# A change to a kernel

A Trainium2 kernel in Tile for eight cores. Each change is traced through the code before it is run; then its result is given, and at the end why.

## The inputs

From the reference program:

~~~python
kernel_name = 'mk_flamingo_gated_d1_seqx_r4_d8b72b'
~~~

The reference program's inputs, by name, type and shape, before any split over the cores:

~~~text
x: bfloat16 [8, 512, 256]
ctx_1024: bfloat16 [8, 1024, 256]
g_xattn: bfloat16 [1]
g_ffn: bfloat16 [1]
L0_xattn_cos: bfloat16 [1024, 32]
L0_xattn_sin: bfloat16 [1024, 32]
L0_xattn_ln_lat_g: bfloat16 [256]
L0_xattn_ln_lat_b: bfloat16 [256]
L0_xattn_ln_ctx_g: bfloat16 [256]
L0_xattn_ln_ctx_b: bfloat16 [256]
L0_xattn_Wq: bfloat16 [256, 1024]
L0_xattn_Wkv: bfloat16 [256, 2048]
L0_xattn_Wo: bfloat16 [1024, 256]
L0_xattn_bo: bfloat16 [256]
L0_ffn_router_w: bfloat16 [64, 256]
L0_ffn_correction_bias: bfloat16 [64]
L0_ffn_up_w: bfloat16 [64, 256, 128]
L0_ffn_down_w: bfloat16 [64, 128, 256]
L0_ffn_shared_up_w: bfloat16 [256, 512]
L0_ffn_shared_down_w: bfloat16 [512, 256]
~~~

## The kernel

This version passes the check below.

~~~python
from contextlib import ExitStack
import concourse.bass as bass
import concourse.tile as tile
from concourse import mybir
from concourse.masks import make_identity
F32 = mybir.dt.float32
BF = mybir.dt.bfloat16
ACT = mybir.ActivationFunctionType
ALU = mybir.AluOpType
AX = mybir.AxisListType
PSUM = bass.MemoryType.PSUM
DRAM = bass.MemoryType.DRAM
CLIP = 11.0
E_LO = 2.789468092868925e-10
EPS = 1e-5
def input_shard_spec():
    b = ("core_a", "core_b", "hbm")
    return {"x": (b, None, None), "ctx_1024": (b, None, None)}
def kernel(tc, ins, outs):
    nc = tc.nc
    V, S, G, T, SY = nc.vector, nc.scalar, nc.gpsimd, nc.tensor, nc.sync
    out = outs[0]
    def after(ins_, dep):
        tc.add_manual_dep(ins_.ins, dep.ins.name,
                          mybir.DependencyInfo(mybir.DependencyClass.Sync, mybir.DependencyReason.DATA),
                          reason="pace the load")
    es = ExitStack()
    con = es.enter_context(tc.tile_pool(name="con", bufs=1))
    pp = es.enter_context(tc.tile_pool(name="pp", bufs=2, space=PSUM))
    dr = es.enter_context(tc.tile_pool(name="dr", bufs=1, space=DRAM))
    eb = ExitStack()
    pb = eb.enter_context(tc.tile_pool(name="pb", bufs=1, side="right"))
    wb = eb.enter_context(tc.tile_pool(name="wb", bufs=2, side="right"))
    ea = ExitStack()
    pa = ea.enter_context(tc.tile_pool(name="pa", bufs=1))
    wa = ea.enter_context(tc.tile_pool(name="wa", bufs=2))
    idf = con.tile([128, 128], F32, name="idf")
    idb = con.tile([128, 128], BF, name="idb")
    make_identity(nc, idf[:])
    G.tensor_copy(idb[:], idf[:])
    mhalf = con.tile([128, 4], F32, name="mhalf")
    V.memset(mhalf[:], -0.5)
    warm = con.tile([128, 2], F32, name="warm")
    S.activation(warm[:], mhalf[:, 0:2], ACT.Exp)
    kT = pb.tile([128, 8, 1024], BF, name="kT")
    zw = kT[:, 0, 0:512]
    V.memset(zw, 0.0)
    sgn = con.tile([128, 1], F32, name="sgn")
    for r in range(4):
        V.memset(sgn[r * 32:(r + 1) * 32, :], -1.0 if r % 2 == 0 else 1.0)
    ctx = pa.tile([128, 8, 256], BF, name="ctx")
    x = pa.tile([128, 4, 256], BF, name="x")
    wkv = pa.tile([128, 2, 2048], BF, name="wkv")
    wq = pa.tile([128, 2, 1024], BF, name="wq")
    wo = con.tile([128, 8, 256], BF, name="wo")
    cs = pa.tile([128, 2, 8, 32], BF, name="cs")
    lnp = pa.tile([128, 4, 2], BF, name="lnp")
    gts = con.tile([128, 2], BF, name="gts")
    bo = pa.tile([128, 256], BF, name="bo")
    rw = con.tile([64, 256], BF, name="rw")
    cbias = con.tile([128, 64], BF, name="cbias")
    upw = con.tile([128, 64, 2, 128], BF, name="upw")
    dnw = con.tile([128, 64, 256], BF, name="dnw")
    suw = con.tile([128, 2, 512], BF, name="suw")
    sdw = con.tile([128, 4, 256], BF, name="sdw")
    cin = ins["ctx_1024"][0, :, :].rearrange("(p i) d -> p i d", i=8)
    for c in range(4):
        SY.dma_start(out=ctx[:, 2 * c:2 * c + 2, :], in_=cin[:, 2 * c:2 * c + 2, :])
    S.dma_start(out=cs[:, 0], in_=ins["L0_xattn_cos"][:, :].rearrange("(p i) d -> p i d", i=8))
    S.dma_start(out=cs[:, 1], in_=ins["L0_xattn_sin"][:, :].rearrange("(p i) d -> p i d", i=8))
    S.dma_start(out=x[:], in_=ins["x"][0, :, :].rearrange("(p i) d -> p i d", i=4))
    for j, nm in enumerate(("ln_ctx_g", "ln_ctx_b", "ln_lat_g", "ln_lat_b")):
        G.dma_start(out=lnp[:, j, :], in_=ins["L0_xattn_" + nm][:].rearrange("(p h) -> p h", h=2))
    wkvv = ins["L0_xattn_Wkv"][:, :].rearrange("(p h) c -> p h c", h=2)
    wqv = ins["L0_xattn_Wq"][:, :].rearrange("(p h) c -> p h c", h=2)
    SY.dma_start(out=wkv[:, :, 0:512], in_=wkvv[:, :, 0:512])
    SY.dma_start(out=wq[:, :, 0:512], in_=wqv[:, :, 0:512])
    SY.dma_start(out=wkv[:, :, 1024:1536], in_=wkvv[:, :, 1024:1536])
    SY.dma_start(out=wkv[:, :, 512:1024], in_=wkvv[:, :, 512:1024])
    SY.dma_start(out=wkv[:, :, 1536:2048], in_=wkvv[:, :, 1536:2048])
    SY.dma_start(out=wq[:, :, 512:1024], in_=wqv[:, :, 512:1024])
    SY.dma_start(out=gts[:, 0:1], in_=ins["g_xattn"][None, :].to_broadcast([128, 1]))
    SY.dma_start(out=gts[:, 1:2], in_=ins["g_ffn"][None, :].to_broadcast([128, 1]))
    SY.dma_start(out=bo[:], in_=ins["L0_xattn_bo"][None, :].to_broadcast([128, 256]))
    def late_loads():
        SY.dma_start(out=cbias[:], in_=ins["L0_ffn_correction_bias"][None, :].to_broadcast([128, 64]))
        SY.dma_start(out=rw[:], in_=ins["L0_ffn_router_w"][:, :])
        SY.dma_start(out=wo[:], in_=ins["L0_xattn_Wo"][:, :].rearrange("(k p) c -> p k c", p=128))
        SY.dma_start(out=suw[:], in_=ins["L0_ffn_shared_up_w"][:, :].rearrange("(p h) c -> p h c", h=2))
        SY.dma_start(out=sdw[:], in_=ins["L0_ffn_shared_down_w"][:, :].rearrange("(k p) c -> p k c", p=128))
    def load_experts(c, dep):
        e0 = c * 8
        a = G.dma_start(out=upw[:, e0:e0 + 8],
                        in_=ins["L0_ffn_up_w"][e0:e0 + 8].rearrange("e (p h) c -> p e h c", h=2))
        b = G.dma_start(out=dnw[:, e0:e0 + 8], in_=ins["L0_ffn_down_w"][e0:e0 + 8].rearrange("e p c -> p e c"))
        after(a, dep)
        after(b, dep)
    from concourse.mybir import EngineType as ET
    es.enter_context(tc.manual_schedule(engines={ET.PE, ET.Activation, ET.DVE}))
    def ln_stats(pool, src, tiles, nm):
        n = len(tiles)
        st = pool.tile([128, n, 6], F32, name=nm + "st")
        mv = pool.tile([128, n, 2], F32, name=nm + "mv")
        for k, i in enumerate(tiles):
            V.bn_stats(st[:, k, :], src[:, i, :])
        for k in range(n):
            V.bn_aggr(mv[:, k, :], st[:, k, :])
        return mv
    ln32 = pa.tile([128, 4, 2], F32, name="ln32")
    chat = pa.tile([128, 8, 256], BF, name="chat")
    ctxT = pa.tile([128, 2, 1024], BF, name="ctxT")
    latT = pa.tile([128, 2, 512], BF, name="latT")
    cs4 = pa.tile([128, 2, 8, 4, 32], BF, name="cs4")
    for c in range(2):
        for r in range(4):
            S.copy(cs4[:, c, :, r, :], cs[:, c])
    csT = pa.tile([128, 2, 1024], BF, name="csT")
    def cs_half(c, half):
        pt = pp.tile([128, 512], BF, name="pt", tag="gen")
        for i in range(4):
            T.transpose(pt[:, i * 128:(i + 1) * 128], cs4[:, c, half * 4 + i].rearrange("p r d -> p (r d)"), idb[:])
        dst = csT[:, c, half * 512:(half + 1) * 512]
        if c == 0:
            S.copy(dst, pt[:])
        else:
            V.tensor_scalar(dst, pt[:], sgn[:, 0:1], None, ALU.mult)
    lst = {}
    def stats(q):
        mv = ln_stats(pa, ctx, (2 * q, 2 * q + 1), f"c{q}")
        ve = pa.tile([128, 2], F32, name=f"cve{q}")
        V.tensor_scalar(ve[:], mv[:, :, 1], EPS, None, ALU.add)
        rs = pa.tile([128, 2], F32, name=f"crs{q}")
        G.tensor_tensor(rs[:], ve[:], mhalf[:, 0:2], ALU.pow)
        lst[q] = (mv, rs)
    def hat(q):
        mv, rs = lst[q]
        for k in range(2):
            i = 2 * q + k
            V.tensor_scalar(chat[:, i, :], ctx[:, i, :], mv[:, k, 0:1], rs[:, k:k + 1], ALU.subtract, ALU.mult)
    def ctx_tr(q):
        pt = pp.tile([128, 2, 256], BF, name="pt", tag="gen")
        for h in range(2):
            for k in range(2):
                T.transpose(pt[:, h, k * 128:(k + 1) * 128], chat[:, 2 * q + k, h::2], idb[:])
        for h in range(2):
            S.activation(ctxT[:, h, q * 256:(q + 1) * 256], pt[:, h, :], ACT.Identity,
                         bias=ln32[:, 1, h:h + 1], scale=ln32[:, 0, h:h + 1])
    xst = {}
    def x_stats():
        mv = ln_stats(pa, x, range(4), "x")
        ve = pa.tile([128, 4], F32, name="xve")
        V.tensor_scalar(ve[:], mv[:, :, 1], 1.0 + EPS, EPS * EPS, ALU.mult, ALU.add)
        rs = pa.tile([128, 4], F32, name="xrs")
        G.tensor_tensor(rs[:], ve[:], mhalf[:], ALU.pow)
        xst[0] = (mv, rs)
    xhat = pa.tile([128, 4, 256], BF, name="xhat")
    def x_hat():
        mv, rs = xst[0]
        for i in range(4):
            V.tensor_scalar(xhat[:, i, :], x[:, i, :], mv[:, i, 0:1], rs[:, i:i + 1], ALU.subtract, ALU.mult)
    def lat_half(h):
        pt = pp.tile([128, 512], BF, name="pt", tag="gen")
        for i in range(4):
            T.transpose(pt[:, i * 128:(i + 1) * 128], xhat[:, i, h::2], idb[:])
        if h == 0:
            S.activation(latT[:, h, :], pt[:], ACT.Identity, bias=ln32[:, 3, h:h + 1], scale=ln32[:, 2, h:h + 1])
        else:
            V.tensor_scalar(latT[:, h, :], pt[:], ln32[:, 2, h:h + 1], ln32[:, 3, h:h + 1], ALU.mult, ALU.add)
    th = con.tile([128, 2], F32, name="th")
    vv = pb.tile([128, 8, 16, 65], BF, name="vv")
    G.memset(vv[:, :, :, 64:65], 1.0)
    qT = pb.tile([128, 8, 512], BF, name="qT")
    attnT = [con.tile([128, 8, 256], BF, name=f"attnT{i}") for i in range(2)]
    rot = [0]
    def ptile(nm):
        rot[0] += 1
        if rot[0] % 3 == 0:
            return pp.tile([128, 512], F32, name=nm, tag="y", bufs=1)
        return pp.tile([128, 512], F32, name=nm, tag="gen")
    def vpiece(c, st):
        pv = ptile("pv")
        for h in range(2):
            T.matmul(pv[:], ctxT[:, h, st * 128:(st + 1) * 128], wkv[:, h, 1024 + c * 512:1024 + (c + 1) * 512],
                     start=(h == 0), stop=(h == 1))
        dst = vv[:, st, c * 8:(c + 1) * 8, 0:64]
        s_ = pv[:].rearrange("p (a b) -> p a b", b=64)
        if st % 2 == 0:
            S.copy(dst, s_)
        else:
            V.tensor_copy(dst, s_)
    krs = {}
    def kpiece(p, c):
        if c == 0:
            krs[p] = wa.tile([128, 1024], BF, name="kr")
        kr = krs[p]
        pk = ptile("pk")
        for h in range(2):
            T.matmul(pk[:], wkv[:, h, p * 128:(p + 1) * 128], ctxT[:, h, c * 512:(c + 1) * 512],
                     start=(h == 0), stop=(h == 1))
        S.copy(kr[:, c * 512:(c + 1) * 512], pk[:])
        if c == 1:
            ks = wa.tile([128, 1024], BF, name="ks")
            krs[p] = (kr, ks)
            for b in range(4):
                o = b ^ 1
                (SY if b % 2 == 0 else G).dma_start(out=ks[b * 32:(b + 1) * 32, :], in_=kr[o * 32:(o + 1) * 32, :])
    def qpiece(p, hf):
        pq = ptile("pq") if hf == 0 else pp.tile([128, 512], F32, name="pq", tag="gen")
        n0 = hf * 256
        for h in range(2):
            T.matmul(pq[:, 0:256], wq[:, h, p * 128:(p + 1) * 128], latT[:, h, n0:n0 + 256], start=(h == 0), stop=(h == 1))
        V.tensor_copy(qT[:, p, n0:n0 + 256], pq[:, 0:256])
    def rope1(p):
        t1 = wa.tile([128, 1024], BF, name="t1")
        dep = V.tensor_tensor(t1[:], krs[p][0][:], csT[:, 0, :], ALU.mult)
        if p >= 2:
            load_experts(p - 2, dep)
        krs[p] = (t1, krs[p][1])
    def rope2(p):
        t1, ks = krs[p]
        t2 = wa.tile([128, 1024], BF, name="t2")
        V.tensor_tensor(t2[:], ks[:], csT[:, 1, :], ALU.mult)
        krs[p] = (t1, t2)
    def rope3(p):
        t1, t2 = krs.pop(p)
        V.tensor_tensor(kT[:, p, :], t1[:], t2[:], ALU.add)
    sc_, pe_, pc_, av_, at_ = {}, {}, {}, {}, {}
    def dec(g):
        return g // 32, (g // 4) % 8, g % 4
    def qk(g):
        hf, p, u = dec(g)
        sc = pp.tile([128, 2, 2, 256], F32, name="sc", tag="sc")
        for s2 in range(2):
            st = 2 * u + s2
            for hh in range(2):
                a = hh * 64
                T.matmul(sc[:, hh, s2, :], kT[a:a + 64, p, st * 128:(st + 1) * 128],
                         qT[a:a + 64, p, hf * 256:hf * 256 + 256], start=True, stop=True)
        pe = wb.tile([128, 2, 2, 256], BF, name="pe", bufs=3)
        S.activation(pe[:], sc[:], ACT.Exp, bias=-CLIP, scale=0.125)
        pe_[g] = pe
    def clip(g):
        pc = wb.tile([128, 2, 2, 256], BF, name="pc", bufs=4)
        V.tensor_scalar(pc[:], pe_.pop(g)[:], 1.0, E_LO, ALU.min, ALU.max)
        pc_[g] = pc
    def avm(g):
        hf, p, u = dec(g)
        if u == 0:
            av_[0] = pp.tile([128, 2, 2, 65], F32, name="av", tag="av", bufs=1)
        av, pc = av_[0], pc_.pop(g)
        for s2 in range(2):
            for hh in range(2):
                for nt in range(2):
                    T.matmul(av[:, hh, nt, :], pc[:, hh, s2, nt * 128:(nt + 1) * 128],
                             vv[:, 2 * u + s2, 2 * p + hh, :], start=(u + s2 + hh + nt == 0),
                             stop=(u == 3 and s2 == 1), skip_group_check=True)
        if u == 3:
            rc = wb.tile([128, 2, 2, 1], F32, name="rc")
            V.reciprocal(rc[:], av[:, :, :, 64:65])
            attn = wb.tile([128, 2, 2, 64], BF, name="attn")
            V.tensor_tensor(attn[:].rearrange("p n h d -> p h n d"), av[:, :, :, 0:64],
                            rc[:].to_broadcast([128, 2, 2, 64]), ALU.mult)
            at_[g] = attn
    def fin(g):
        hf, p, u = dec(g)
        attn = at_.pop(g)
        pt = pp.tile([128, 256], BF, name="pta", tag="gen")
        for nt in range(2):
            T.transpose(pt[:, nt * 128:(nt + 1) * 128], attn[:, nt].rearrange("p h d -> p (h d)"), idb[:])
        V.tensor_copy(attnT[hf][:, p, :], pt[:])
    def spin(n):
        pz = pp.tile([128, 512], F32, name="pz", tag="av", bufs=1)
        for _ in range(n):
            T.matmul(pz[:], zw[:, 0:128], zw, start=True, stop=True)
    spin(9)
    S.copy(ln32[:, 0:2], lnp[:, 0:2])
    stats(0)
    stats(1)
    hat(0)
    ctx_tr(0)
    cs_half(0, 0)
    spin(1)
    stats(2)
    hat(1)
    ctx_tr(1)
    cs_half(0, 1)
    kpiece(0, 0)
    stats(3)
    hat(2)
    spin(1)
    ctx_tr(2)
    hat(3)
    ctx_tr(3)
    spin(2)
    kpiece(0, 1)
    x_stats()
    S.copy(ln32[:, 2:4], lnp[:, 2:4])
    x_hat()
    cs_half(1, 0)
    cs_half(1, 1)
    rope1(0)
    lat_half(0)
    lat_half(1)
    qpiece(0, 0)
    kpiece(1, 0)
    kpiece(1, 1)
    rope2(0)
    rope3(0)
    vpiece(0, 0)
    vpiece(0, 1)
    late_loads()
    S.activation(th[:], gts[:], ACT.Tanh)
    xb = con.tile([128, 4, 256], F32, name="xb")
    def make_xb():
        tbo = pa.tile([128, 256], F32, name="tbo")
        V.tensor_scalar(tbo[:], bo[:], th[:, 0:1], None, ALU.mult)
        dep = V.tensor_tensor(xb[:], x[:], tbo[:].unsqueeze(1).to_broadcast([128, 4, 256]), ALU.add)
        load_experts(6, dep)
        load_experts(7, dep)
    fills = {}
    def put(slot, *fs):
        fills.setdefault(slot, []).extend(fs)
    lates = {}
    def late(slot, *fs):
        lates.setdefault(slot, []).extend(fs)
    put(0, lambda: vpiece(0, 2))
    late(0, lambda: rope1(1))
    late(1, lambda: rope2(1))
    late(2, lambda: rope3(1))
    put(1, lambda: vpiece(0, 3), lambda: kpiece(2, 0))
    put(2, lambda: vpiece(0, 4), lambda: kpiece(2, 1), lambda: qpiece(1, 0))
    late(3, lambda: rope1(2))
    late(5, lambda: rope2(2))
    late(6, lambda: rope3(2))
    put(3, lambda: vpiece(0, 5))
    put(4, lambda: vpiece(0, 6))
    put(5, lambda: vpiece(0, 7), lambda: qpiece(2, 0))
    for p in range(3, 8):
        put(4 * p - 9, lambda p=p: kpiece(p, 0))
        put(4 * p - 8, lambda p=p: kpiece(p, 1))
        put(4 * p - 6, lambda p=p: qpiece(p, 0))
        late(4 * p - 7, lambda p=p: rope1(p))
        late(4 * p - 5, lambda p=p: rope2(p))
        late(4 * p - 4, lambda p=p: rope3(p))
    for i, s0 in enumerate((6, 9, 10, 13, 14, 17, 18, 18)):
        put(s0, lambda i=i: vpiece(1, i))
    for p in range(8):
        put(21 + p + p // 2, lambda p=p: qpiece(p, 1))
    late(27, make_xb)
    x1 = con.tile([128, 4, 256], F32, name="x1")
    rT = con.tile([128, 2, 64], F32, name="rT")
    xTb = [con.tile([128, 2, 256], BF, name=f"xTb{i}") for i in range(2)]
    cBs = {}
    def trans(hf, pool, pf):
        if hf == 0:
            rwf = pf.tile([64, 256], F32, name="rwf")
            V.tensor_copy(rwf[:], rw[:])
            pt = pp.tile([128, 2, 64], F32, name="ptr", tag="gen")
            for h in range(2):
                T.transpose(pt[:, h, :], rwf[:, h::2], idf[0:64, 0:64])
            V.tensor_copy(rT[:], pt[:])
        mv1 = pf.tile([128, 2, 2], F32, name=f"mv1{hf}")
        st1 = pf.tile([128, 2, 6], F32, name=f"st1{hf}")
        vt = pf.tile([128, 2], F32, name=f"vt{hf}")
        frs = pf.tile([128, 2], F32, name=f"frs{hf}")
        po = [None, None]
        def wo_(nt):
            po[nt] = pp.tile([128, 256], F32, name="po", tag="gen")
            for k in range(8):
                T.matmul(po[nt][:], attnT[hf][:, k, nt * 128:(nt + 1) * 128], wo[:, k, :], start=(k == 0), stop=(k == 7))
        def x1_(nt):
            V.scalar_tensor_tensor(x1[:, 2 * hf + nt, :], po[nt][:], th[:, 0:1], xb[:, 2 * hf + nt, :], ALU.mult, ALU.add)
        def bn_(nt):
            V.bn_stats(st1[:, nt, :], x1[:, 2 * hf + nt, :])
        wo_(0)
        yield
        x1_(0)
        wo_(1)
        yield
        bn_(0)
        x1_(1)
        yield
        V.bn_aggr(mv1[:, 0, :], st1[:, 0, :])
        bn_(1)
        V.bn_aggr(mv1[:, 1, :], st1[:, 1, :])
        V.tensor_scalar(vt[:], mv1[:, :, 1], EPS, None, ALU.add)
        G.tensor_tensor(frs[:], vt[:], mhalf[:, 0:2], ALU.pow)
        yield
        yield
        xn = pf.tile([128, 2, 256], F32, name="xn", tag="xn")
        for i in range(2):
            V.tensor_scalar(xn[:, i, :], x1[:, 2 * hf + i, :], mv1[:, i, 0:1], frs[:, i:i + 1],
                            ALU.subtract, ALU.mult)
        yield
        yield
        xTf = pf.tile([128, 2, 256], F32, name="xTf", tag="xTf")
        pt = pp.tile([128, 2, 256], F32, name="ptf", tag="gen")
        for h in range(2):
            for i in range(2):
                T.transpose(pt[:, h, i * 128:(i + 1) * 128], xn[:, i, h::2], idf[:])
        yield
        S.copy(xTf[:], pt[:])
        V.tensor_copy(xTb[hf][:], pt[:])
        yield
        yield
        plg = pp.tile([128, 2, 64], F32, name="plg", tag="gen")
        for i in range(2):
            for h in range(2):
                T.matmul(plg[:, i, :], xTf[:, h, i * 128:(i + 1) * 128], rT[:, h, :], start=(h == 0), stop=(h == 1))
        tl = lambda n, *sh, dt=F32: pf.tile([128, *sh], dt, name=n, tag="r_" + n)
        sco = tl("sco", 2, 64)
        S.activation(sco[:], plg[:], ACT.Exp, scale=-1.0)
        yield
        sfc = tl("sfc", 2, 64)
        V.tensor_scalar(sco[:], sco[:], 1.0, None, ALU.add)
        V.reciprocal(sco[:, 0, :], sco[:, 0, :])
        yield
        V.reciprocal(sco[:, 1, :], sco[:, 1, :])
        V.tensor_tensor(sfc[:], sco[:], cbias[:].unsqueeze(1).to_broadcast([128, 2, 64]), ALU.add)
        yield
        a = sfc[:].rearrange("p i (g e) -> p (i g) e", e=8)
        t8 = tl("t8", 16, 8)
        for k in range(16):
            V.max(t8[:, k, :], a[:, k, :])
            if k % 6 == 5:
                yield
        gs = tl("gs", 2, 8)
        V.tensor_tensor(gs[:].rearrange("p i g -> p (i g)"), t8[:, :, 0], t8[:, :, 1], ALU.add)
        g8 = tl("g8", 2, 8)
        yield
        for i in range(2):
            V.max(g8[:, i, :], gs[:, i, :])
        gm = tl("gm", 2, 8)
        V.tensor_tensor(gm[:], gs[:], g8[:, :, 3:4].to_broadcast([128, 2, 8]), ALU.is_ge)
        yield
        msk = tl("msk", 2, 64)
        V.tensor_tensor(msk[:].rearrange("p i (g e) -> p (i g) e", e=8), a,
                        gm[:].rearrange("p i g -> p (i g)").unsqueeze(2).to_broadcast([128, 16, 8]), ALU.mult)
        m8, rp = tl("m8", 2, 8), tl("rep", 2, 64)
        for i in range(2):
            V.max(m8[:, i, :], msk[:, i, :])
        yield
        for i in range(2):
            V.match_replace(rp[:, i, :], m8[:, i, :], msk[:, i, :], -1e30)
        w = tl("w", 2, 64)
        V.tensor_tensor(w[:], rp[:], msk[:], ALU.is_lt)
        yield
        V.tensor_tensor(w[:], w[:], sco[:], ALU.mult)
        ws = tl("ws", 2)
        V.tensor_reduce(ws[:], w[:], AX.X, ALU.add)
        yield
        V.tensor_scalar(ws[:], ws[:], 1e-20, 0.4, ALU.add, ALU.mult)
        wr = tl("wr", 2, 1)
        V.reciprocal(wr[:, :, 0], ws[:])
        cmb = tl("cmb", 2, 64, dt=BF)
        V.tensor_tensor(cmb[:], w[:], wr[:].to_broadcast([128, 2, 64]), ALU.mult)
        yield
        yield
        pc = pp.tile([64, 256], BF, name="pcT", tag="gen")
        for i in range(2):
            T.transpose(pc[:, i * 128:(i + 1) * 128], cmb[:, i, :], idb[:])
        yield
        cT = con.tile([64, 256], BF, name=f"cT{hf}")
        V.tensor_copy(cT[:], pc[:])
        cd = dr.tile([64, 256], BF, name=f"cd{hf}")
        SY.dma_start(out=cd[:], in_=cT[:])
        cB = pool.tile([128, 64, 256], BF, name=f"cB{hf}")
        cBs[hf] = cB
        for c in range(8):
            SY.dma_start(out=cB[:, c * 8:(c + 1) * 8, :],
                         in_=cd[c * 8:(c + 1) * 8, :].unsqueeze(0).to_broadcast([128, 8, 256]))
    NE = 68
    pools = {}
    class Ffn:
        def __init__(self, t0, nt, steps, ytag, lag):
            self.t0, self.nt, self.blocks, self.lag = t0, nt, steps, lag
            self.y = pp.tile([128, nt, 256], F32, name=f"y{t0}", tag=ytag, bufs=1)
            self.j = 0
            self.hs = {}
        def up(self, j):
            bl, tag, pool = self.blocks[j]
            work = pools[pool]
            n, hf, N = len(bl), self.t0 // 2, self.nt * 128
            n0 = (self.t0 % 2) * 128
            sc = pp.tile([128, n, N], F32, name="u", tag=tag)
            for k, b in enumerate(bl):
                for h in range(2):
                    wt = suw[:, h, b * 128:(b + 1) * 128] if b < 4 else upw[:, b - 4, h, :]
                    T.matmul(sc[:, k, :], wt, xTb[hf][:, h, n0:n0 + N], start=(h == 0), stop=(h == 1))
            r = work.tile([128, n, N], BF, name="r")
            S.activation(r[:], sc[:], ACT.Relu)
            hh = work.tile([128, n, N], BF, name="hh")
            if bl[-1] < 4:
                V.tensor_tensor(hh[:], r[:], r[:], ALU.mult)
            else:
                q = work.tile([128, n, N], BF, name="q")
                if hf == 0 and pool == "g" and j % 2:
                    S.activation(q[:], r[:], ACT.Square)
                else:
                    V.tensor_tensor(q[:], r[:], r[:], ALU.mult)
                V.tensor_tensor(hh[:], q[:], cBs[hf][:, bl[0] - 4:bl[0] - 4 + n, n0:n0 + N], ALU.mult)
            self.hs[j] = hh
        def down(self, j):
            hh = self.hs.pop(j)
            for k, b in enumerate(self.blocks[j][0]):
                wt = sdw[:, b, :] if b < 4 else dnw[:, b - 4, :]
                for i in range(self.nt):
                    T.matmul(self.y[:, i, :], hh[:, k, i * 128:(i + 1) * 128], wt,
                             start=(b == 0 and i == 0), stop=(b == NE - 1), skip_group_check=True)
        def step(self):
            nj = len(self.blocks)
            j = self.j
            if j >= nj + self.lag:
                return False
            if j < nj:
                self.up(j)
            if j >= self.lag:
                self.down(j - self.lag)
            self.j += 1
            return True
        def finish(self):
            while self.step():
                pass
            t0, nt = self.t0, self.nt
            yo = con.tile([128, nt * 256], BF, name=f"yo{t0}")
            V.scalar_tensor_tensor(yo[:], self.y[:].rearrange("p a b -> p (a b)"), th[:, 1:2],
                                   x1[:, t0:t0 + nt, :].rearrange("p a b -> p (a b)"), ALU.mult, ALU.add)
            return yo
    def emit(t0, nt, yo):
        ev = pg.tile([128, 8, nt * 256], BF, name=f"ev{t0}", tag=f"ev{nt}")
        with tc.collective(replica_groups=[list(range(8))], shared_outs=[ev[:]], sems=1) as cc:
            (recv,) = cc.sems
            inc = cc.remote_dma_broadcast_einops(ev[:], yo[:], remote_sem=recv, repeat="R p f -> S p R f")
            cc.wait_inc(recv, inc, acquire=[ev[:]])
        SY.dma_start(out=out[:, :, :].rearrange("r (p i) d -> p r (i d)", i=4)[:, :, t0 * 256:(t0 + nt) * 256],
                     in_=ev[:])
    LAG = 3
    st = {}
    seqA = {}
    for s in (48, 52):
        seqA[s] = 1
    for g in range(64):
        if g == 34:
            ea.close()
            ef = ExitStack()
            pf = ef.enter_context(tc.tile_pool(name="pf", bufs=1, reuse_waits="tile"))
            wf = ef.enter_context(tc.tile_pool(name="wf", bufs=3, reuse_waits="tile"))
            pools["f"] = wf
            st["t"] = trans(0, pf, pf)
        qk(g)
        for f in fills.get(g, ()):
            f()
        if g >= LAG:
            avm(g - LAG)
        if g >= 1:
            clip(g - 1)
        if g % 4 == LAG % 4 and g > 4:
            fin(g - LAG - 1)
        for f in lates.get(g, ()):
            f()
        if g >= 36 and st["t"]:
            next(st["t"], None)
        for _ in range(seqA.get(g, 0)):
            if "f" not in st:
                st["f"] = Ffn(0, 2, [([2 * j, 2 * j + 1], "gen", "f") for j in range(7)]
                              + [([2 * j, 2 * j + 1], "sc", "g") for j in range(7, 34)], "y", 2)
            st["f"].step()
    fA = st["f"]
    clip(63)
    avm(61)
    avm(62)
    avm(63)
    fA.step()
    fin(63)
    eb.close()
    eg = ExitStack()
    pg = eg.enter_context(tc.tile_pool(name="pg", bufs=1, side="right", reuse_waits="tile"))
    wg = eg.enter_context(tc.tile_pool(name="wg", bufs=3, side="right", reuse_waits="tile"))
    pools["g"] = wg
    for _ in trans(1, pg, pf):
        fA.step()
    emit(0, 2, fA.finish())
    bl = [[0, 1, 2, 3]] + [list(range(b, min(b + 8, NE))) for b in range(4, 60, 8)] + [[60, 61, 62, 63], [64, 65], [66, 67]]
    f2 = Ffn(2, 1, [(b, "sc", "g") for b in bl[:-3] + [list(range(60, 68))]], "av", 2)
    emit(2, 1, f2.finish())
    f3 = Ffn(3, 1, [(b, "sc", "g") for b in bl], "y", 2)
    emit(3, 1, f3.finish())
    eg.close()
    ef.close()
    es.close()
~~~

## The check

Each version is built for the chip and then run in the instruction-level simulator with its race detector on. The run must end, and the outputs must be finite and agree with the reference within bounds. A version can fail by a data race, a semaphore race, a deadlock, NaN or inf, wrong values, a read of memory that it has not written, or a refusal by the build. The simulator fills memory that was never written with NaN and refuses most reads of bytes that still belong to an earlier tile. Tile gives a tile its slot at its first write; tiles of one tag take their slots in the order in which the code first writes them, while other ready work may be reordered; a deadlock over slots is found when the kernel is built.

## Change 1, to the kernel above

~~~diff
--- before.py
+++ after.py
@@ -12,6 +12,7 @@
 DRAM = bass.MemoryType.DRAM
 CLIP = 11.0
 E_LO = 2.789468092868925e-10
+R_MAX_BITS = 0x49742400
 EPS = 1e-5
 def input_shard_spec():
     b = ("core_a", "core_b", "hbm")
@@ -224,6 +225,7 @@
     def rope3(p):
         t1, t2 = krs.pop(p)
         V.tensor_tensor(kT[:, p, :], t1[:], t2[:], ALU.add)
+    rcs = [con.tile([128, 8, 2, 2, 1], F32, name=f"rcs{i}") for i in range(2)]
     sc_, pe_, pc_, av_, at_ = {}, {}, {}, {}, {}
     def dec(g):
         return g // 32, (g // 4) % 8, g % 4
@@ -255,11 +257,11 @@
                              vv[:, 2 * u + s2, 2 * p + hh, :], start=(u + s2 + hh + nt == 0),
                              stop=(u == 3 and s2 == 1), skip_group_check=True)
         if u == 3:
-            rc = wb.tile([128, 2, 2, 1], F32, name="rc")
-            V.reciprocal(rc[:], av[:, :, :, 64:65])
+            rc = rcs[hf][:, p]
+            V.reciprocal(rc, av[:, :, :, 64:65])
             attn = wb.tile([128, 2, 2, 64], BF, name="attn")
             V.tensor_tensor(attn[:].rearrange("p n h d -> p h n d"), av[:, :, :, 0:64],
-                            rc[:].to_broadcast([128, 2, 2, 64]), ALU.mult)
+                            rc.to_broadcast([128, 2, 2, 64]), ALU.mult)
             at_[g] = attn
     def fin(g):
         hf, p, u = dec(g)
@@ -268,6 +270,62 @@
         for nt in range(2):
             T.transpose(pt[:, nt * 128:(nt + 1) * 128], attn[:, nt].rearrange("p h d -> p (h d)"), idb[:])
         V.tensor_copy(attnT[hf][:, p, :], pt[:])
+    grd = {}
+    def guard_a(hf):
+        m1 = con.tile([128, 1], F32, name=f"gm{hf}")
+        V.tensor_reduce(m1[:], rcs[hf][:].rearrange("p a b c o -> p (a b c o)"), AX.X, ALU.max)
+        grd[hf] = m1
+    def guard_b(hf):
+        pt = pp.tile([1, 128], F32, name="ptg", tag="gen")
+        T.transpose(pt[:], grd[hf][:], idf[:])
+        grd[hf] = pt
+    def guard_c(hf):
+        m2 = con.tile([1, 1], F32, name=f"gx{hf}")
+        V.tensor_reduce(m2[:], grd[hf][:], AX.X, ALU.max)
+        grd[hf] = m2
+    def guard_d(hf, otag):
+        rv = nc.values_load(grd[hf][:].bitcast(mybir.dt.int32),
+                            engines=[ET.PE, ET.Activation, ET.DVE, ET.Pool, ET.SP],
+                            skip_runtime_bounds_check_because="only compared with a constant")
+        with tc.If(rv >= R_MAX_BITS):
+            redo(hf, otag)
+    def redo(hf, otag):
+        gp = pools["pf"]
+        for p in range(8):
+            attn = gp.tile([128, 2, 2, 64], BF, name="gattn")
+            for hh in range(2):
+                a = hh * 64
+                for nt in range(2):
+                    n0 = hf * 256 + nt * 128
+                    sc = pp.tile([128, 2, 512], F32, name="sc", tag="sc")
+                    for c in range(2):
+                        T.matmul(sc[:, c, :], qT[a:a + 64, p, n0:n0 + 128], kT[a:a + 64, p, c * 512:(c + 1) * 512],
+                                 start=True, stop=True)
+                    t = gp.tile([128, 1024], BF, name="gt")
+                    sc1 = sc[:].rearrange("p a b -> p (a b)")
+                    nm = gp.tile([128, 1], F32, name="nm")
+                    V.tensor_reduce(nm[:], sc1, AX.X, ALU.max)
+                    V.tensor_scalar(nm[:], nm[:], 8.0 * CLIP, -8.0 * CLIP, ALU.min, ALU.max)
+                    V.tensor_scalar(nm[:], nm[:], -0.125, None, ALU.mult)
+                    V.tensor_scalar(sc1, sc1, 8.0 * CLIP, -8.0 * CLIP, ALU.min, ALU.max)
+                    S.activation(t[:], sc1, ACT.Exp, bias=nm[:, 0:1], scale=0.125)
+                    pt = pp.tile([128, 1024], BF, name="ptr", tag="gen")
+                    for st in range(8):
+                        T.transpose(pt[:, st * 128:(st + 1) * 128], t[:, st * 128:(st + 1) * 128], idb[:])
+                    pc = gp.tile([128, 1024], BF, name="gpc")
+                    V.tensor_copy(pc[:], pt[:])
+                    ov = pp.tile([128, 65], F32, name="ov", tag=otag, bufs=1)
+                    for st in range(8):
+                        T.matmul(ov[:], pc[:, st * 128:(st + 1) * 128], vv[:, st, 2 * p + hh, :],
+                                 start=(st == 0), stop=(st == 7))
+                    rr = gp.tile([128, 1], F32, name="rr")
+                    V.reciprocal(rr[:], ov[:, 64:65])
+                    V.tensor_scalar(attn[:, nt, hh, :], ov[:, 0:64], rr[:, 0:1], None, ALU.mult)
+            pt = pp.tile([128, 256], BF, name="pta", tag="gen")
+            for nt in range(2):
+                T.transpose(pt[:, nt * 128:(nt + 1) * 128], attn[:, nt].rearrange("p h d -> p (h d)"), idb[:])
+            V.tensor_copy(attnT[hf][:, p, :], pt[:])
+    pools = {}
     def spin(n):
         pz = pp.tile([128, 512], F32, name="pz", tag="av", bufs=1)
         for _ in range(n):
@@ -460,7 +518,7 @@
         for i in range(2):
             T.transpose(pc[:, i * 128:(i + 1) * 128], cmb[:, i, :], idb[:])
         yield
-        cT = con.tile([64, 256], BF, name=f"cT{hf}")
+        cT = con.tile([64, 256], BF, name=f"cT{hf}", tag="cT")
         V.tensor_copy(cT[:], pc[:])
         cd = dr.tile([64, 256], BF, name=f"cd{hf}")
         SY.dma_start(out=cd[:], in_=cT[:])
@@ -470,7 +528,6 @@
             SY.dma_start(out=cB[:, c * 8:(c + 1) * 8, :],
                          in_=cd[c * 8:(c + 1) * 8, :].unsqueeze(0).to_broadcast([128, 8, 256]))
     NE = 68
-    pools = {}
     class Ffn:
         def __init__(self, t0, nt, steps, ytag, lag):
             self.t0, self.nt, self.blocks, self.lag = t0, nt, steps, lag
@@ -487,13 +544,13 @@
                 for h in range(2):
                     wt = suw[:, h, b * 128:(b + 1) * 128] if b < 4 else upw[:, b - 4, h, :]
                     T.matmul(sc[:, k, :], wt, xTb[hf][:, h, n0:n0 + N], start=(h == 0), stop=(h == 1))
-            r = work.tile([128, n, N], BF, name="r")
+            r = work.tile([128, n, N], BF, name="r", bufs=2)
             S.activation(r[:], sc[:], ACT.Relu)
             hh = work.tile([128, n, N], BF, name="hh")
             if bl[-1] < 4:
                 V.tensor_tensor(hh[:], r[:], r[:], ALU.mult)
             else:
-                q = work.tile([128, n, N], BF, name="q")
+                q = work.tile([128, n, N], BF, name="q", bufs=2)
                 if hf == 0 and pool == "g" and j % 2:
                     S.activation(q[:], r[:], ACT.Square)
                 else:
@@ -537,7 +594,7 @@
     LAG = 3
     st = {}
     seqA = {}
-    for s in (48, 52):
+    for s in (50, 54):
         seqA[s] = 1
     for g in range(64):
         if g == 34:
@@ -546,6 +603,7 @@
             pf = ef.enter_context(tc.tile_pool(name="pf", bufs=1, reuse_waits="tile"))
             wf = ef.enter_context(tc.tile_pool(name="wf", bufs=3, reuse_waits="tile"))
             pools["f"] = wf
+            pools["pf"] = pf
             st["t"] = trans(0, pf, pf)
         qk(g)
         for f in fills.get(g, ()):
@@ -558,12 +616,20 @@
             fin(g - LAG - 1)
         for f in lates.get(g, ()):
             f()
-        if g >= 36 and st["t"]:
+        if g == 35:
+            guard_a(0)
+        if g == 36:
+            guard_b(0)
+        if g == 37:
+            guard_c(0)
+        if g == 38:
+            guard_d(0, "y")
+        if g >= 39 and st["t"]:
             next(st["t"], None)
         for _ in range(seqA.get(g, 0)):
             if "f" not in st:
-                st["f"] = Ffn(0, 2, [([2 * j, 2 * j + 1], "gen", "f") for j in range(7)]
-                              + [([2 * j, 2 * j + 1], "sc", "g") for j in range(7, 34)], "y", 2)
+                st["f"] = Ffn(0, 2, [([2 * j, 2 * j + 1], "gen", "f") for j in range(10)]
+                              + [([2 * j, 2 * j + 1], "sc", "g") for j in range(10, 34)], "y", 2)
             st["f"].step()
     fA = st["f"]
     clip(63)
@@ -572,6 +638,13 @@
     avm(63)
     fA.step()
     fin(63)
+    guard_a(1)
+    fA.step()
+    guard_b(1)
+    fA.step()
+    guard_c(1)
+    fA.step()
+    guard_d(1, "av")
     eb.close()
     eg = ExitStack()
     pg = eg.enter_context(tc.tile_pool(name="pg", bufs=1, side="right", reuse_waits="tile"))
~~~

### Trace

1. Hunks in order.
 - `R_MAX_BITS` is a constant.
 - `rcs`: two `con` tiles of [128,8,2,2,1] F32.
 - `avm` writes its reciprocal into `rcs[hf][:, p]` in place of the `wb` tile `rc`.
 - `guard_a..d` and `redo` are new. They use a "gen" PSUM tile, two small `con` tiles per half, a register load, a `tc.If`, and tags "sc", "gen" and `otag`. `pools` moves up.
 - `cT0` and `cT1` share tag "cT".
 - `r` and `q` drop to `bufs=2`.
 - The FFN steps move from slots 48, 52 to 50, 54. The guards sit at g=35..38 and `next` starts at 39. Ten "gen" blocks replace seven. Three extra `fA.step()` calls surround the second guard.

2. Who writes `rcs` before `guard_a` reads it? `avm(g-LAG)` with u==3 writes slot p. For hf=0 the groups are 3, 7, ..., 31, and avm(31) runs at g=34. `guard_a(0)` at g=35 therefore reads eight written slots, 32 floats per partition. For hf=1 the last is avm(63), ahead of `guard_a(1)`. The division reads `rc.to_broadcast` on a [128,2,2,1] slice, the old shape. No byte is read unwritten.

3. Guard operands. `T.transpose(pt, grd, idf)` turns [128,1] F32 into [1,128] F32 in PSUM, one bank. VectorE reduces it along the free dimension into [1,1] F32 in SBUF, with one PSUM input. That cell, viewed as int32, is loaded on all five engines. 0x49742400 is 1e6 as a float and lies below 2^31. The reciprocals are positive, since each sum is at least 1024·E_LO, so integer order matches float order. `ET` is bound in `kernel` before any guard runs.

4. Could a "gen" slot be held in a cycle? `guard_b(0)` at g=36 takes one of two slots and `guard_c(0)` at g=37 releases it; `fin` runs only at g%4==3, so nothing intervenes. On the second guard, `guard_b(1)` holds one slot while `fA.step()` takes the other for `u`, released by its Relu. The PE, ACT and DVE orders are consistent, so no cycle forms.

5. PSUM of `redo`. The banks are gen 2, y 1, sc 2×2, av 1, together eight. `sc` [128,2,512] F32 is 4096 B, the same as the attention `sc`; `ptr` of 1024 BF is 2048 B, one bank; `ov` is 260 B. With otag "y" at g=38, is y owned? `ptile` users of y come from `vpiece`, `kpiece` and `qpiece(p,0)`, whose fills end well before g=38, and the Ffn `y` is first written after group 63. At the second guard y holds fA's sums, and "av" is chosen; av's last reader is avm(63)'s division. The open accumulation survives, because `first_mm` clears only its own bank.

6. `redo` by hand, first trip p=0, hh=0, nt=0: lhsT `qT[0:64,0,n0:n0+128]` and rhs `kT[0:64,0,0:512]` give queries by 512 keys per bank. Row maximum, clamp to ±88 and the factor -0.125 give the bias; the in-place clamp writes F32 to PSUM, the 4-byte dtype that the Trainium skill's PSUM page requires. Exp gives t with row maximum 1. Eight transposes give keys by queries, and `vv[:, st, 2p+hh, :]` has the same key tile. Last trip p=7, hh=1, nt=1: rows 64:128, V head 15. `attn[:, nt, hh, :]` matches the layout of `fin`. The formula equals the clipped softmax up to a common factor.

7. Do matmuls on different row tiles meet in a bank? Each (hh, nt) writes its own `sc` tile, successive ones in different slots, and a slot is reused only after its reader. The PSUM page's row-tile collision needs one bank at one time, which does not arise.

8. Lifetimes around `redo`. For hf=0, `fin(31)` runs at g=35 and the `If` at g=38; `trans(0)` first reads attnT[0] through `wo_(0)` at g=39. All qT columns 0:256 and every kT p precede. For hf=1, fin(63) precedes and `eb.close()` follows, so kT, qT and vv are still alive. `pf` is open, and its `gattn`, `gt`, `gpc` are each finished before the next write.

9. Does the delayed generator finish in time? Yields of `trans` before cB: 1–3 around wo and x1, 4–5 after frs, 6–7 after xn, 8 ptf, 9–10 xTb, 11 sco, 12–13, two in the max loop, 16 to 20, two after cmb, 23 pcT. So 23 yields, and the 24th `next` creates `cBs[0]`. Calls run at g=39..63, 25 of them; the 24th is g=62. `up(2)`, the first block needing cBs[0], comes after avm(63). `xTb[0]` is written at the ninth call, g=47, before `up(0)` at 50. The margin is one call, and it suffices.

10. Block indices: steps 0 and 1 at g=50 and 54, 2 before fin(63), 3, 4, 5 around the guards, then 6 onward inside trans(1). Pool "g" is first looked up at j=10, after `pools["g"] = wg`. Blocks 6–9 on "gen" alongside trans(1) occupy the places that 3–6 had. `hh` with three buffers holds j-2..j under lag 2; `r` and `q` are consumed within one step, so two slots do.

11. Space, bytes per partition. Early phase: `con` changes by -512 (cT) +256 (rcs) and four tiny tiles, `wb` loses rc, so the sum shrinks slightly; by hand con 96952 + right 56576 + pa 42000 + wa 16384 = 211912, against 212184 before and about 208 KiB available. Middle: con 96952, right 56576, pf 46264 with redo's 4616, wf 7168: 206960. Last: 96952 + 46264 + 7168 + pg 45056 + wg 14336 = 209776, below the former 211544. Small-tile padding leaves it within reach.

12. `cT1` reuses cT0's slot: its writer must wait for the DMA `cd <- cT0`, issued at g=62, which depends on nothing later. No cycle.

13. Values under an untaken `If`: no tile first written inside is read outside, and attnT keeps its `fin` data. Taken or not, the loads sit on all engines used within (PE, ACT, DVE).

14. Forecast: no fault was followed to a failure. The riskiest new access is `redo` overwriting attnT and borrowing "y" and "av"; the placements `guard_d(0, "y")` before the first `next`, and `guard_d(1, "av")` before `eb.close()`, close it. What remains is how the builder treats a conditional in a manual schedule, which the printed lines do not show failing.

Verdict before the run: it passes the check (chance of passing: 75 in 100).

### Result

The version passed the check.

## Why change 1 passed

A near version deadlocked:

~~~text
concourse.bass_interp.DeadlockException: Deadlock detected!
Tile pe_1382 (needed by I-1377, BassTileConditionalBlock from kernel.py::290) is waiting for a slot of tag 'pe' (without tag= or offset=, a tile's tag is its name) of pool 'wb' (bufs=3); only 1 of that tag's slots is held (by pe_1355), but this control-flow block can't start until as many are free as its body uses.
If the tiles on a line above must be live at the same time, raise bufs= for their tag or give some of them another tag.
Core 0, ins I-2475, InstMatmult from kernel.py::239 deadlocked waiting for instruction I-1377, BassTileConditionalBlock from kernel.py::290 to start in instruction I-2475
[cut]
~~~

From that version to this one (the hunks that bear on the fault; 3 others are left out):

~~~diff
--- before.py
+++ after.py
@@ -291,6 +291,7 @@
             redo(hf, otag)
     def redo(hf, otag):
+        gp = pools["pf"]
         for p in range(8):
-            attn = wb.tile([128, 2, 2, 64], BF, name="attn")
+            attn = gp.tile([128, 2, 2, 64], BF, name="gattn")
             for hh in range(2):
                 a = hh * 64
@@ -301,7 +302,7 @@
                         T.matmul(sc[:, c, :], qT[a:a + 64, p, n0:n0 + 128], kT[a:a + 64, p, c * 512:(c + 1) * 512],
                                  start=True, stop=True)
-                    t = wb.tile([128, 1024], BF, name="pe", bufs=3)
+                    t = gp.tile([128, 1024], BF, name="gt")
                     sc1 = sc[:].rearrange("p a b -> p (a b)")
-                    nm = wb.tile([128, 1], F32, name="nm")
+                    nm = gp.tile([128, 1], F32, name="nm")
                     V.tensor_reduce(nm[:], sc1, AX.X, ALU.max)
                     V.tensor_scalar(nm[:], nm[:], 8.0 * CLIP, -8.0 * CLIP, ALU.min, ALU.max)
@@ -312,5 +313,5 @@
                     for st in range(8):
                         T.transpose(pt[:, st * 128:(st + 1) * 128], t[:, st * 128:(st + 1) * 128], idb[:])
-                    pc = wb.tile([128, 1024], BF, name="pc", bufs=4)
+                    pc = gp.tile([128, 1024], BF, name="gpc")
                     V.tensor_copy(pc[:], pt[:])
                     ov = pp.tile([128, 65], F32, name="ov", tag=otag, bufs=1)
@@ -544,5 +545,5 @@
                     wt = suw[:, h, b * 128:(b + 1) * 128] if b < 4 else upw[:, b - 4, h, :]
                     T.matmul(sc[:, k, :], wt, xTb[hf][:, h, n0:n0 + N], start=(h == 0), stop=(h == 1))
-            r = work.tile([128, n, N], BF, name="r")
+            r = work.tile([128, n, N], BF, name="r", bufs=2)
             S.activation(r[:], sc[:], ACT.Relu)
             hh = work.tile([128, n, N], BF, name="hh")
@@ -550,5 +551,5 @@
                 V.tensor_tensor(hh[:], r[:], r[:], ALU.mult)
             else:
-                q = work.tile([128, n, N], BF, name="q")
+                q = work.tile([128, n, N], BF, name="q", bufs=2)
                 if hf == 0 and pool == "g" and j % 2:
                     S.activation(q[:], r[:], ACT.Square)
@@ -603,4 +604,5 @@
             wf = ef.enter_context(tc.tile_pool(name="wf", bufs=3, reuse_waits="tile"))
             pools["f"] = wf
+            pools["pf"] = pf
             st["t"] = trans(0, pf, pf)
         qk(g)
~~~

The delicate place is the `tc.If` dropped into a running pipeline at g=38. The near version's message states the rule: the block cannot start until as many slots of each tag are free as its body uses.

There `redo` took name "pe" from `wb` (three slots). `qk(38)` had just written a pe tile. Its reader `clip(38)` is called at g=39, behind the block in the manual DVE order, so the slot could not come free. By the code, "pc" (groups 36, 37) and "attn" (written by `avm(35)`, read by `fin(35)` at g=39) were also live, though the message names only pe.

In this version `gp = pools["pf"]` with `gattn`, `gt`, `gpc` gives the body tags that nothing outside uses.

The PSUM tags are free too. `qk(38)` emits its Exp before the block. `guard_c(0)` has drained the gen tile, and `g >= 39` keeps `trans(0)` from holding a `po` across it. "y" has been idle since the fills. At the second guard fA's steps so far use "gen" and hold "y", so "sc" and "av" are free.

`bufs=2` on `r` and `q` pays for the 4616 bytes: with three each, the last phase would total 215920 before padding, above the about 208 KiB available (not run).

On a chip. No chip run of this version is shown, and a pass in the simulator leaves that open.

The trace in hindsight. The forecast was right. Steps 4, 5 and 8 came nearest: they show gen drained, "y" and "av" idle, and `pf` open at the guards. None asks whether every slot that the conditional body uses is free before it starts, nor why `gp` replaces `wb`, so the decisive point was only partly reached. Step 14 left the builder's handling of the conditional open; the pass settles that for this placement. Step 11's totals recount, padding apart, as do step 9's 23 yields.

To carry over. When a conditional block is put inside a software pipeline under a manual schedule, list each pool tag from which its body takes new tiles and check that as many of its slots as the body uses are free, not held by a tile still waiting for a reader issued after the block.
